# Weight mask moved from the weight-splitting stage to the stage-1 PSUM evacuation, with buffers, semaphores and engine roles rearranged to match

A Trainium2 kernel in raw Bass, reviewed for correctness before it was run.

## The reference

~~~python
import numpy as np
import jax
import jax.numpy as jnp
def _softmax(x, axis=-1):
    return jax.nn.softmax(x, axis=axis)
def _gelu(x):
    return jax.nn.gelu(x, approximate=True)
def _silu(x):
    return jax.nn.silu(x)
def _sigmoid(x):
    return jax.nn.sigmoid(x)
def _layernorm(x, axis=-1, eps=1e-05):
    m = jnp.mean(x, axis=axis, keepdims=True)
    v = jnp.var(x, axis=axis, keepdims=True)
    return (x - m) / jnp.sqrt(v + eps)
def _scatter_add(tgt, idx, src, axis=0):
    return tgt.at[idx].add(src)
def _segment_sum(src, seg, n):
    return jax.ops.segment_sum(src, seg, n)
kernel_name = 'mk_cond_resid_d1_seqx_r2_b8e4bc'
def setup_inputs(seed: int=0):
    np.random.seed(seed)
    _w = jnp.asarray
    def _rec_inputs():
        import jax
        import jax.numpy as jnp
        _rk = jax.random.key(seed)
        x = 7.22e-05 + 1 * jax.random.normal(jax.random.fold_in(_rk, 1), (128, 128, 512), jnp.float32)
        _lenS = 128 - jax.random.randint(jax.random.fold_in(_rk, 7), (128,), 0, max(1, 128 // 4) + 1, jnp.int32)
        _lenS2 = 128 - jax.random.randint(jax.random.fold_in(_rk, 8), (128,), 0, max(1, 128 // 4) + 1, jnp.int32)
        cond_8 = jax.random.uniform(jax.random.fold_in(_rk, 11), (128, 8), jnp.float32, 0.0, 0.999837)
        return (x, cond_8)
    x, cond_8 = _rec_inputs()
    def _L0_cond_setup():
        import jax, jax.numpy as jnp
        import numpy as np
        key = jax.random.key(seed)
        k1, k2, k3, k4, k5 = jax.random.split(key, 5)
        B, N, T, O, G = (32, 128, 512, 512, 8)
        x = jax.random.normal(k1, (B, N, T), dtype=jnp.float32)
        y = jax.random.uniform(k2, (B, G), dtype=jnp.float32)
        weight = jax.random.normal(k3, (G, O, T), dtype=jnp.float32) * (1.0 / np.sqrt(T))
        mask = jax.random.uniform(k4, (O, T), dtype=jnp.float32)
        bias = jax.random.normal(k5, (O,), dtype=jnp.float32)
        return {'x': x, 'y': y, 'weight': weight, 'mask': mask, 'bias': bias}
    _L0_cond_all = _L0_cond_setup()
    _L0_cond_in = {k: v for k, v in _L0_cond_all.items() if k in ('weight', 'mask', 'bias')}
    del _L0_cond_all
    return {'x': x, 'cond_8': cond_8, 'L0_cond_weight': _L0_cond_in['weight'], 'L0_cond_mask': _L0_cond_in['mask'], 'L0_cond_bias': _L0_cond_in['bias']}
def reference(x, cond_8, L0_cond_weight, L0_cond_mask, L0_cond_bias):
    import jax
    import jax.numpy as jnp
    def _L0_cond_ref(x, y, weight, mask, bias):
        import jax, jax.numpy as jnp
        import numpy as np
        masked_w = weight * mask[None, :, :]
        w_bot = jnp.einsum('bg,got->bot', y, masked_w)
        return jnp.einsum('bnt,bot->bno', x, w_bot) + bias
    x = x + _L0_cond_ref(x, cond_8, L0_cond_weight, L0_cond_mask, L0_cond_bias)
    return x
_drawn_inputs = setup_inputs
def setup_inputs(seed=0):
    import zlib
    import numpy as np
    out = dict(_drawn_inputs(seed))
    spreads = {}
    factors = {}
    for name, (base, spread) in spreads.items():
        noise = np.random.default_rng([zlib.crc32(name.encode()), seed]).standard_normal(out[name].shape)
        drawn = base * np.exp(spread * noise) if base else spread * noise
        out[name] = jnp.asarray(drawn.astype(out[name].dtype))
    for name, factor in factors.items():
        out[name] = (out[name] * factor).astype(out[name].dtype)
    return out
~~~

## The kernel before

This version passed the check below.

~~~python
import concourse.bass as bass
from concourse import mybir
from contextlib import ExitStack
NB, NN, NT, NO, NG = 128, 128, 512, 512, 8
P = 128
BB = 32
BATCHES = NB // BB
SLICE = 128
SLICES = NO // SLICE
KT = NT // P
OJ = 2
OG = 8
CO = OG * OJ
CS = SLICE // CO
ROWS = NG * OJ
TWICE = ((0, (0, 1)), (1, (0, 1)))
ONCE = ((0, 2), (2, 0))
PROD = 6
KROWS = PROD * ROWS
BANK = 512
CW = OG * P
LC = 2
RING = 4
GB = BANK // NN
GROUPS = BB // GB
UNITS = BATCHES * SLICES
CHUNKS = KT * CS
BURST = CHUNKS // GROUPS
PIECES = SLICES * KT
HW = CW // 2
HALVES = 2 * PIECES
EARLY = 14
RAW = (5, 3)
PARTS = (6, 3)
MASKS = RING
MROW = 96
START = 6
EACH = 3
S1B = 4
S2B = 2
MB = 2
Y_STEPS = 5 + 3 * OJ
X_AT = [2 + 17 * g // 10 for g in range(GROUPS)]
def cond_resid_kernel(nc: bass.Bass, x, w, mask, y, bias, spread, pick, out, scratch):
    fp32 = mybir.dt.float32
    bf16 = mybir.dt.bfloat16
    ALU = mybir.AluOpType
    ACT = mybir.ActivationFunctionType
    assert HW == BANK and BB * OJ * OG == BANK and BURST == S1B and KROWS <= MROW and MROW + CS * OJ <= P
    tasks = []
    halves = iter(range(HALVES + 2))
    def prepare(n):
        for _ in range(n):
            h = next(halves, None)
            if h is not None:
                tasks.extend((kind, j) for kind, j in (("store", h - 2), ("mask", h), ("split", h - 1))
                             if 0 <= j < HALVES)
    prepare(START)
    for k in range(KT):
        tasks += [("s1", c) for c in range(k * CS, (k + 1) * CS)]
        prepare(EACH)
    for g in range(UNITS * GROUPS):
        if g + GROUPS < UNITS * GROUPS:
            tasks += [("s1", (g + GROUPS) * BURST + c) for c in range(BURST)]
        prepare(1)
        tasks.append(("s2", g))
    ctx = ExitStack()
    with ctx:
        def sb(name, shape, dt):
            return ctx.enter_context(nc.sbuf_tensor(name, shape, dt))
        def sem(name):
            return ctx.enter_context(nc.semaphore(name))
        WB = KT * BB * SLICE
        wbot = [sb(f"wbot{i}", [P, WB], fp32) for i in range(2)]
        xs = sb("xs", [P, BB, KT, NN], fp32)
        wring = sb("wring", [P, RING, LC * CW], bf16)
        mask_sb = [wring[MROW:MROW + CS * OJ, i, :].bitcast(fp32) for i in range(MASKS)]
        small = sb("small", [P, NB * OJ], bf16)
        ydiag = small[0:KROWS, :].rearrange("p (b o) -> p b o", o=OJ)
        spread_sb = small[MROW:MROW + CS * OJ, :].bitcast(fp32)
        bias_sb = sb("bias_sb", [P, SLICES], fp32)
        def wtile(u):
            return wbot[u % 2][:, :].rearrange("p (k b o) -> p k b o", k=KT, b=BB)
        def staged(g):
            u, gg = divmod(g, GROUPS)
            return wtile(u)[:, KT - 1, gg * GB:(gg + 1) * GB, :]
        room = [WB // 2]
        def early(words):
            room[0] += words
            assert room[0] <= WB
            return wbot[1][:, room[0] - words:room[0]]
        raw = ([early(HW) for _ in range(RAW[0])],
               [sb(f"raw{i}", [P, HW], fp32)[:, :] for i in range(RAW[1])])
        parts = ([early(3 * HW // 2).bitcast(bf16).rearrange("p (j c) -> p j c", j=3) for _ in range(PARTS[0])],
                 [sb(f"parts{i}", [P, 3, HW], bf16)[:, :, :] for i in range(PARTS[1])])
        def slot(ring, h):
            late = h >= EARLY
            h0 = EARLY if late else 0
            n = len(ring[late])
            return ring[late][(h - h0) % n], h - n if h - n >= h0 else None
        y_rep = wbot[0][0:KROWS, 0:NB]
        y_rest = wbot[0][0:KROWS, NB:2 * NB]
        y_sum = wbot[0][0:KROWS, 2 * NB:4 * NB].rearrange("p (o b) -> p o b", o=OJ)
        pick_sb = wbot[0][0:KROWS, 7 * NB:7 * NB + 3 * OJ]
        y_bf = [wbot[0][0:KROWS, (4 + i) * NB:(4 + i) * NB + NB // 2].bitcast(bf16) for i in range(3)]
        ps1 = [ctx.enter_context(nc.psum_tensor(f"ps1_{i}", [P, BANK], fp32)) for i in range(S1B)]
        ps2 = [ctx.enter_context(nc.psum_tensor(f"ps2_{i}", [P, BANK], fp32)) for i in range(S2B)]
        psm = [ctx.enter_context(nc.psum_tensor(f"psm_{i}", [P, BANK], fp32)) for i in range(MB)]
        s_const = sem("s_const")
        s_raw = [sem(f"s_raw{i}") for i in range(RAW[0] + RAW[1])]
        s_mask = [sem(f"s_mask{i}") for i in range(MASKS)]
        s_mrep = sem("s_mrep")
        s_masked = sem("s_masked")
        s_w1 = sem("s_w1")
        s_rest = sem("s_rest")
        s_w2 = sem("s_w2")
        s_w3 = sem("s_w3")
        s_scr = [sem(f"s_scr{i}") for i in range(HALVES)]
        s_y = sem("s_y")
        s_wring = [sem(f"s_wring{i}") for i in range(RING)]
        s_s1 = sem("s_s1")
        s_eva = sem("s_eva")
        s_evd = sem("s_evd")
        s_x = [sem(f"s_x{i}") for i in range(GROUPS)]
        s_s2 = sem("s_s2")
        s_o = sem("s_o")
        s_out = [sem(f"s_out{i}") for i in range(2)]
        block = ctx.enter_context(nc.Block())
        def scratch_written(eng, h):
            eng.wait_ge(s_scr[h], 16)
        def raw_loaded(eng, h):
            late = h >= EARLY
            h0 = EARLY if late else 0
            i, turn = (h - h0) % RAW[late], (h - h0) // RAW[late]
            eng.wait_ge(s_raw[i + (RAW[0] if late else 0)], 16 * (turn + 1))
        def load_raw(eng, h):
            dst, before = slot(raw, h)
            if before is not None:
                eng.wait_ge(s_w3, before + 1)
            late = h >= EARLY
            i = (h - (EARLY if late else 0)) % RAW[late] + (RAW[0] if late else 0)
            eng.dma_start(dst, w[h // 2, :, h % 2 * HW:(h % 2 + 1) * HW]).then_inc(s_raw[i], 16)
            piece = h // 2
            if h % 2 == 0:
                if piece >= MASKS:
                    eng.wait_ge(s_mrep, 2 * (piece - MASKS + 1))
                eng.dma_start(mask_sb[piece % MASKS], mask[piece]).then_inc(s_mask[piece % MASKS], 16)
        def evacuated(eng, chunks):
            if chunks > 0:
                eng.wait_ge(s_eva, (chunks + 1) // 2)
            if chunks > 1:
                eng.wait_ge(s_evd, chunks // 2)
        def evacuate(eng, n):
            u, c = divmod(n, CHUNKS)
            k, c = divmod(c, CS)
            eng.wait_ge(s_s1, n + 1)
            if u >= 2:
                eng.wait_ge(s_s2, GROUPS * (u - 1))
                if k == KT - 1:
                    eng.wait_ge(s_out[u % 2], 16 * GROUPS * (u // 2))
            if u == 1 and k == KT // 2 and c < 2:
                for h in range(EARLY):
                    scratch_written(eng, h)
            dst = wtile(u)[:, k, :, c * CO:(c + 1) * CO].rearrange("p b (g o) -> p g b o", o=OJ)
            src = ps1[n % S1B][:, :].rearrange("p (g b o) -> p g b o", g=OG, o=OJ)
            if n % 2 == 0:
                eng.activation(dst, src, ACT.Copy).then_inc(s_eva, 1)
            else:
                eng.tensor_copy(dst, src).then_inc(s_evd, 1)
        @block.sync
        def _(eng):
            for at in range(0, KROWS, 2 * ROWS):
                eng.dma_start(y_rep[at:at + 2 * ROWS, :],
                              bass.AP(tensor=y.tensor, offset=y.offset,
                                      ap=[[NB, NG], [0, 2 * OJ], [1, NB]])).then_inc(s_const, 16)
            eng.dma_start(pick_sb, pick).then_inc(s_const, 16)
            eng.dma_start(spread_sb, spread).then_inc(s_const, 16)
            eng.dma_start(bias_sb[:, :], bias).then_inc(s_const, 16)
            def load_chunks(m):
                if m * LC >= UNITS * CHUNKS:
                    return
                u, c = divmod(m * LC, CHUNKS)
                k, c = divmod(c, CS)
                piece = (u % SLICES) * KT + k
                if u < SLICES:
                    scratch_written(eng, 2 * piece)
                    scratch_written(eng, 2 * piece + 1)
                if m >= RING:
                    eng.wait_ge(s_s1, (m - RING + 1) * LC)
                at, row = scratch[piece, 0, c:c + LC, :], CS * CW
                twice = bass.AP(tensor=at.tensor, offset=at.offset,
                                ap=[[row, 2 * ROWS], [0, 2], [1, LC * CW]])
                once = bass.AP(tensor=at.tensor, offset=at.offset,
                               ap=[[row, ROWS], [2 * ROWS * row, 2], [1, LC * CW]])
                eng.dma_start(wring[0:4 * ROWS, m % RING, :], twice).then_inc(s_wring[m % RING], 16)
                eng.dma_start(wring[4 * ROWS:KROWS, m % RING, :], once).then_inc(s_wring[m % RING], 16)
            def load_x(batch, g):
                if batch:
                    eng.wait_ge(s_o, (SLICES * batch - 1) * GROUPS + g + 1)
                eng.dma_start(xs[:, g * GB:(g + 1) * GB, :, :], x[batch, :, g * GB:(g + 1) * GB, :, :])\
                   .then_inc(s_x[g], 16)
            for m in range(RING - 1):
                load_chunks(m)
            for kind, i in tasks:
                if kind == "s1":
                    if i % LC == 0:
                        load_chunks(i // LC + RING - 1)
                    if i < CHUNKS and i % (CHUNKS // 2) == CHUNKS // 2 - 1:
                        load_x(0, i // (CHUNKS // 2))
                if kind == "s2":
                    if i < GROUPS - 2:
                        load_x(0, i + 2)
                    for batch in range(1, BATCHES):
                        at = i - (batch * SLICES - 1) * GROUPS
                        if at in X_AT:
                            load_x(batch, X_AT.index(at))
        @block.gpsimd
        def _(eng):
            for kind, h in tasks:
                if kind == "split":
                    src, to = slot(raw, h)[0], slot(parts, h)[0]
                    eng.wait_ge(s_rest, h + 1)
                    eng.wait_ge(s_w2, h + 1)
                    eng.tensor_tensor(to[:, 2, :], src, to[:, 1, :], ALU.subtract).then_inc(s_w3, 1)
        @block.scalar
        def _(eng):
            def store_out(g):
                u, gg = divmod(g, GROUPS)
                eng.wait_ge(s_o, g + 1)
                eng.dma_start(out[u, :, gg * GB:(gg + 1) * GB, :], staged(g)).then_inc(s_out[u % 2], 16)
            for h in range(RAW[0]):
                load_raw(eng, h)
            loaded = RAW[0]
            for kind, i in tasks:
                if kind == "mask":
                    to, before = slot(parts, i)
                    if before is not None:
                        scratch_written(eng, before)
                    eng.wait_ge(s_masked, i + 1)
                    eng.activation(to[:, 0, :], slot(raw, i)[0], ACT.Copy).then_inc(s_w1, 1)
                if kind == "split":
                    eng.wait_ge(s_rest, i + 1)
                    eng.activation(slot(parts, i)[0][:, 1, :], slot(raw, i)[0], ACT.Copy).then_inc(s_w2, 1)
                if kind == "store":
                    eng.wait_ge(s_w3, i + 1)
                    eng.dma_start(scratch[i // 2].rearrange("j p c -> p j c")[:, :, i % 2 * HW:(i % 2 + 1) * HW],
                                  slot(parts, i)[0]).then_inc(s_scr[i], 16)
                    while loaded < HALVES and (slot(raw, loaded)[1] is None or slot(raw, loaded)[1] <= i):
                        load_raw(eng, loaded)
                        loaded += 1
                if kind == "s1" and i % 2 == 0:
                    if i == 0:
                        eng.wait_ge(s_y, Y_STEPS)
                    evacuate(eng, i)
                if kind == "s2" and i:
                    store_out(i - 1)
            store_out(UNITS * GROUPS - 1)
            for i in range(2):
                eng.wait_ge(s_out[i], 16 * GROUPS * (UNITS // 2))
            for h in range(HALVES):
                scratch_written(eng, h)
        @block.vector
        def _(eng):
            steps = [0]
            def step(ins):
                steps[0] += 1
                ins.then_inc(s_y, 1)
                eng.wait_ge(s_y, steps[0])
            eng.wait_ge(s_const, 16 * 6)
            step(eng.tensor_copy(y_bf[0], y_rep))
            step(eng.tensor_tensor(y_rest, y_rep, y_bf[0], ALU.subtract))
            step(eng.tensor_copy(y_bf[1], y_rest))
            step(eng.tensor_tensor(y_rest, y_rest, y_bf[1], ALU.subtract))
            step(eng.tensor_copy(y_bf[2], y_rest))
            for o in range(OJ):
                step(eng.tensor_scalar(y_sum[:, o, :], y_bf[0], pick_sb[:, o:o + 1], None, ALU.mult))
                step(eng.scalar_tensor_tensor(out=y_sum[:, o, :], in0=y_bf[1],
                                              scalar=pick_sb[:, OJ + o:OJ + o + 1],
                                              in1=y_sum[:, o, :], op0=ALU.mult, op1=ALU.add))
                step(eng.scalar_tensor_tensor(out=ydiag[:, :, o], in0=y_bf[2],
                                              scalar=pick_sb[:, 2 * OJ + o:2 * OJ + o + 1],
                                              in1=y_sum[:, o, :], op0=ALU.mult, op1=ALU.add))
            assert steps[0] == Y_STEPS
            for kind, i in tasks:
                if kind == "mask":
                    src = slot(raw, i)[0]
                    raw_loaded(eng, i)
                    eng.wait_ge(s_mrep, i + 1)
                    eng.tensor_tensor(src, psm[i % MB][:, :], src, ALU.mult).then_inc(s_masked, 1)
                if kind == "split":
                    src = slot(raw, i)[0]
                    eng.wait_ge(s_masked, i + 1)
                    eng.wait_ge(s_w1, i + 1)
                    eng.tensor_tensor(src, src, slot(parts, i)[0][:, 0, :], ALU.subtract).then_inc(s_rest, 1)
                if kind == "s1" and i % 2 == 1:
                    evacuate(eng, i)
                if kind == "s2":
                    u, gg = divmod(i, GROUPS)
                    sl = u % SLICES
                    eng.wait_ge(s_s2, i + 1)
                    eng.scalar_tensor_tensor(
                        out=staged(i), in0=ps2[i % S2B][:, :].rearrange("p (b n) -> p b n", b=GB),
                        scalar=bias_sb[:, sl:sl + 1], in1=xs[:, gg * GB:(gg + 1) * GB, sl, :],
                        op0=ALU.add, op1=ALU.add).then_inc(s_o, 1)
        @block.tensor
        def _(eng):
            eng.wait_ge(s_const, 16 * 6)
            for kind, i in tasks:
                if kind == "mask":
                    piece = i // 2
                    eng.wait_ge(s_mask[piece % MASKS], 16 * (piece // MASKS + 1))
                    if i >= MB:
                        eng.wait_ge(s_masked, i - MB + 1)
                    eng.matmul(psm[i % MB][:, :], spread_sb,
                               mask_sb[piece % MASKS][:, i % 2 * HW:(i % 2 + 1) * HW],
                               start=True, stop=True).then_inc(s_mrep, 1)
                if kind == "s1":
                    m, batch = i // LC, i // CHUNKS // SLICES
                    if i == 0:
                        eng.wait_ge(s_y, Y_STEPS)
                    if i % LC == 0:
                        eng.wait_ge(s_wring[m % RING], 32 * (m // RING + 1))
                    evacuated(eng, i - S1B + 1)
                    for og in range(OG):
                        cols, row = BB * OJ, (i % LC) * CW + og * P
                        ins = eng.matmul(ps1[i % S1B][:, og * cols:(og + 1) * cols],
                                         wring[0:KROWS, m % RING, row:row + P],
                                         ydiag[:, batch * BB:(batch + 1) * BB, :]
                                         .rearrange("p b o -> p (b o)"), start=True, stop=True)
                    ins.then_inc(s_s1, 1)
                if kind == "s2":
                    u, gg = divmod(i, GROUPS)
                    if gg == 0:
                        evacuated(eng, (u + 1) * CHUNKS)
                    eng.wait_ge(s_x[gg], 16 * (u // SLICES + 1))
                    if i >= S2B:
                        eng.wait_ge(s_o, i - S2B + 1)
                    for b in range(GB):
                        for k in range(KT):
                            ins = eng.matmul(ps2[i % S2B][:, b * NN:(b + 1) * NN],
                                             wtile(u)[:, k, gg * GB + b, :], xs[:, gg * GB + b, k, :],
                                             start=(k == 0), stop=(k == KT - 1))
                    ins.then_inc(s_s2, 1)
def kernel(x, cond_8, L0_cond_weight, L0_cond_mask, L0_cond_bias):
    import numpy as np
    import concourse.bacc as bacc
    from concourse.bass_utils import run_bass_kernel_spmd
    fp32 = mybir.dt.float32
    nc = bacc.Bacc("TRN2", target_bir_lowering=False, num_devices=1, dynamic_dma_scratch_size=64)
    a = {
        "x": np.asarray(x).reshape(BATCHES, BB, NN, KT, P).transpose(0, 4, 1, 3, 2),
        "w": np.asarray(L0_cond_weight).reshape(NG, SLICES, CS, OG, OJ, KT, P)
        .transpose(1, 5, 0, 4, 2, 3, 6).reshape(PIECES, P, CW),
        "mask": np.asarray(L0_cond_mask).reshape(SLICES, CS, OG, OJ, KT, P)
        .transpose(0, 4, 3, 1, 2, 5).reshape(PIECES, CS * OJ, CW),
        "y": np.asarray(cond_8).T,
        "bias": np.asarray(L0_cond_bias).reshape(SLICES, SLICE).T,
    }
    a["spread"] = np.tile(np.eye(CS * OJ, dtype=np.float32), (1, NG))
    pick = np.zeros((KROWS, 3, OJ), np.float32)
    for r in range(ROWS):
        for w_part, y_parts in TWICE:
            for d, y_part in enumerate(y_parts):
                pick[(w_part * ROWS + r) * 2 + d, y_part, r % OJ] = 1
        for d, (_, y_part) in enumerate(ONCE):
            pick[4 * ROWS + r * 2 + d, y_part, r % OJ] = 1
    a["pick"] = pick.reshape(KROWS, 3 * OJ)
    arrays, aps = {}, {}
    for name, v in a.items():
        arrays[f"in_{name}"] = v = np.ascontiguousarray(v)
        aps[name] = nc.dram_tensor(f"in_{name}", v.shape, mybir.dt.from_np(v.dtype), kind="ExternalInput").ap()
    out = nc.dram_tensor("out", (UNITS, SLICE, BB, NN), fp32, kind="ExternalOutput").ap()
    scratch = nc.dram_tensor("w_parts", (PIECES, 3, P, CW), mybir.dt.bfloat16, kind="Internal").ap()
    cond_resid_kernel(nc, aps["x"], aps["w"], aps["mask"], aps["y"], aps["bias"], aps["spread"], aps["pick"],
                      out, scratch)
    r = run_bass_kernel_spmd(nc, [arrays], core_ids=[0])
    got = r.results[0]["out"].reshape(BATCHES, SLICES, SLICE, BB, NN)
    return np.ascontiguousarray(got.transpose(0, 3, 4, 1, 2)).reshape(NB, NN, NO)
~~~

## The change

The mask does not depend on the condition index, so it can multiply the combined weights once they are summed instead of every raw weight. The change drops the PE replication of the mask and splits the unmasked weights into three bf16 parts. VectorE now evacuates each stage-1 bank with one `tensor_tensor` that multiplies by a broadcast mask tile, reloaded in two halves per unit. The two freed PSUM banks go to stage 2, and ScalarE no longer evacuates.

~~~diff
--- before.py
+++ after.py
@@ -28,33 +28,31 @@
 BURST = CHUNKS // GROUPS
 PIECES = SLICES * KT
 HW = CW // 2
 HALVES = 2 * PIECES
-EARLY = 14
-RAW = (5, 3)
+EARLY = 12
+RAW = (5, 2)
 PARTS = (6, 3)
-MASKS = RING
-MROW = 96
+MK = 2
 START = 6
-EACH = 3
+EACH = 2
 S1B = 4
-S2B = 2
-MB = 2
+S2B = 4
 Y_STEPS = 5 + 3 * OJ
 X_AT = [2 + 17 * g // 10 for g in range(GROUPS)]
-def cond_resid_kernel(nc: bass.Bass, x, w, mask, y, bias, spread, pick, out, scratch):
+def cond_resid_kernel(nc: bass.Bass, x, w, mask, y, bias, pick, out, scratch):
     fp32 = mybir.dt.float32
     bf16 = mybir.dt.bfloat16
     ALU = mybir.AluOpType
     ACT = mybir.ActivationFunctionType
-    assert HW == BANK and BB * OJ * OG == BANK and BURST == S1B and KROWS <= MROW and MROW + CS * OJ <= P
+    assert HW == BANK and BB * OJ * OG == BANK and BURST == S1B
     tasks = []
     halves = iter(range(HALVES + 2))
     def prepare(n):
         for _ in range(n):
             h = next(halves, None)
             if h is not None:
-                tasks.extend((kind, j) for kind, j in (("store", h - 2), ("mask", h), ("split", h - 1))
+                tasks.extend((kind, j) for kind, j in (("store", h - 2), ("first", h), ("rest", h - 1))
                              if 0 <= j < HALVES)
     prepare(START)
     for k in range(KT):
         tasks += [("s1", c) for c in range(k * CS, (k + 1) * CS)]
@@ -72,13 +70,11 @@
             return ctx.enter_context(nc.semaphore(name))
         WB = KT * BB * SLICE
         wbot = [sb(f"wbot{i}", [P, WB], fp32) for i in range(2)]
         xs = sb("xs", [P, BB, KT, NN], fp32)
-        wring = sb("wring", [P, RING, LC * CW], bf16)
-        mask_sb = [wring[MROW:MROW + CS * OJ, i, :].bitcast(fp32) for i in range(MASKS)]
-        small = sb("small", [P, NB * OJ], bf16)
-        ydiag = small[0:KROWS, :].rearrange("p (b o) -> p b o", o=OJ)
-        spread_sb = small[MROW:MROW + CS * OJ, :].bitcast(fp32)
+        wring = sb("wring", [KROWS, RING, LC * CW], bf16)
+        ydiag = sb("ydiag", [KROWS, NB, OJ], bf16)
+        mask_sb = sb("mask_sb", [P, KT, SLICE], fp32)
         bias_sb = sb("bias_sb", [P, SLICES], fp32)
         def wtile(u):
             return wbot[u % 2][:, :].rearrange("p (k b o) -> p k b o", k=KT, b=BB)
         def staged(g):
@@ -104,24 +100,20 @@
         pick_sb = wbot[0][0:KROWS, 7 * NB:7 * NB + 3 * OJ]
         y_bf = [wbot[0][0:KROWS, (4 + i) * NB:(4 + i) * NB + NB // 2].bitcast(bf16) for i in range(3)]
         ps1 = [ctx.enter_context(nc.psum_tensor(f"ps1_{i}", [P, BANK], fp32)) for i in range(S1B)]
         ps2 = [ctx.enter_context(nc.psum_tensor(f"ps2_{i}", [P, BANK], fp32)) for i in range(S2B)]
-        psm = [ctx.enter_context(nc.psum_tensor(f"psm_{i}", [P, BANK], fp32)) for i in range(MB)]
         s_const = sem("s_const")
         s_raw = [sem(f"s_raw{i}") for i in range(RAW[0] + RAW[1])]
-        s_mask = [sem(f"s_mask{i}") for i in range(MASKS)]
-        s_mrep = sem("s_mrep")
-        s_masked = sem("s_masked")
+        s_mask = [sem(f"s_mask{i}") for i in range(KT // MK)]
         s_w1 = sem("s_w1")
         s_rest = sem("s_rest")
         s_w2 = sem("s_w2")
         s_w3 = sem("s_w3")
         s_scr = [sem(f"s_scr{i}") for i in range(HALVES)]
         s_y = sem("s_y")
         s_wring = [sem(f"s_wring{i}") for i in range(RING)]
         s_s1 = sem("s_s1")
-        s_eva = sem("s_eva")
-        s_evd = sem("s_evd")
+        s_ev = sem("s_ev")
         s_x = [sem(f"s_x{i}") for i in range(GROUPS)]
         s_s2 = sem("s_s2")
         s_o = sem("s_o")
         s_out = [sem(f"s_out{i}") for i in range(2)]
@@ -139,43 +131,22 @@
                 eng.wait_ge(s_w3, before + 1)
             late = h >= EARLY
             i = (h - (EARLY if late else 0)) % RAW[late] + (RAW[0] if late else 0)
             eng.dma_start(dst, w[h // 2, :, h % 2 * HW:(h % 2 + 1) * HW]).then_inc(s_raw[i], 16)
-            piece = h // 2
-            if h % 2 == 0:
-                if piece >= MASKS:
-                    eng.wait_ge(s_mrep, 2 * (piece - MASKS + 1))
-                eng.dma_start(mask_sb[piece % MASKS], mask[piece]).then_inc(s_mask[piece % MASKS], 16)
-        def evacuated(eng, chunks):
-            if chunks > 0:
-                eng.wait_ge(s_eva, (chunks + 1) // 2)
-            if chunks > 1:
-                eng.wait_ge(s_evd, chunks // 2)
-        def evacuate(eng, n):
-            u, c = divmod(n, CHUNKS)
-            k, c = divmod(c, CS)
-            eng.wait_ge(s_s1, n + 1)
-            if u >= 2:
-                eng.wait_ge(s_s2, GROUPS * (u - 1))
-                if k == KT - 1:
-                    eng.wait_ge(s_out[u % 2], 16 * GROUPS * (u // 2))
-            if u == 1 and k == KT // 2 and c < 2:
-                for h in range(EARLY):
-                    scratch_written(eng, h)
-            dst = wtile(u)[:, k, :, c * CO:(c + 1) * CO].rearrange("p b (g o) -> p g b o", o=OJ)
-            src = ps1[n % S1B][:, :].rearrange("p (g b o) -> p g b o", g=OG, o=OJ)
-            if n % 2 == 0:
-                eng.activation(dst, src, ACT.Copy).then_inc(s_eva, 1)
-            else:
-                eng.tensor_copy(dst, src).then_inc(s_evd, 1)
         @block.sync
         def _(eng):
+            def load_mask(u, i):
+                if u:
+                    eng.wait_ge(s_ev, (u - 1) * CHUNKS + (i + 1) * MK * CS)
+                eng.dma_start(mask_sb[:, i * MK:(i + 1) * MK, :], mask[u % SLICES, :, i * MK:(i + 1) * MK, :])\
+                   .then_inc(s_mask[i], 16)
             for at in range(0, KROWS, 2 * ROWS):
                 eng.dma_start(y_rep[at:at + 2 * ROWS, :],
                               bass.AP(tensor=y.tensor, offset=y.offset,
                                       ap=[[NB, NG], [0, 2 * OJ], [1, NB]])).then_inc(s_const, 16)
             eng.dma_start(pick_sb, pick).then_inc(s_const, 16)
-            eng.dma_start(spread_sb, spread).then_inc(s_const, 16)
+            load_mask(0, 0)
+            load_mask(0, 1)
             eng.dma_start(bias_sb[:, :], bias).then_inc(s_const, 16)
             def load_chunks(m):
                 if m * LC >= UNITS * CHUNKS:
                     return
@@ -204,8 +175,10 @@
             for kind, i in tasks:
                 if kind == "s1":
                     if i % LC == 0:
                         load_chunks(i // LC + RING - 1)
+                    if i >= MK * CS and i % (MK * CS) == BURST:
+                        load_mask(*divmod(i // (MK * CS) - 1 + KT // MK, KT // MK))
                     if i < CHUNKS and i % (CHUNKS // 2) == CHUNKS // 2 - 1:
                         load_x(0, i // (CHUNKS // 2))
                 if kind == "s2":
                     if i < GROUPS - 2:
@@ -216,9 +189,9 @@
                             load_x(batch, X_AT.index(at))
         @block.gpsimd
         def _(eng):
             for kind, h in tasks:
-                if kind == "split":
+                if kind == "rest":
                     src, to = slot(raw, h)[0], slot(parts, h)[0]
                     eng.wait_ge(s_rest, h + 1)
                     eng.wait_ge(s_w2, h + 1)
                     eng.tensor_tensor(to[:, 2, :], src, to[:, 1, :], ALU.subtract).then_inc(s_w3, 1)
@@ -231,15 +204,15 @@
             for h in range(RAW[0]):
                 load_raw(eng, h)
             loaded = RAW[0]
             for kind, i in tasks:
-                if kind == "mask":
+                if kind == "first":
                     to, before = slot(parts, i)
                     if before is not None:
                         scratch_written(eng, before)
-                    eng.wait_ge(s_masked, i + 1)
+                    raw_loaded(eng, i)
                     eng.activation(to[:, 0, :], slot(raw, i)[0], ACT.Copy).then_inc(s_w1, 1)
-                if kind == "split":
+                if kind == "rest":
                     eng.wait_ge(s_rest, i + 1)
                     eng.activation(slot(parts, i)[0][:, 1, :], slot(raw, i)[0], ACT.Copy).then_inc(s_w2, 1)
                 if kind == "store":
                     eng.wait_ge(s_w3, i + 1)
@@ -247,12 +220,8 @@
                                   slot(parts, i)[0]).then_inc(s_scr[i], 16)
                     while loaded < HALVES and (slot(raw, loaded)[1] is None or slot(raw, loaded)[1] <= i):
                         load_raw(eng, loaded)
                         loaded += 1
-                if kind == "s1" and i % 2 == 0:
-                    if i == 0:
-                        eng.wait_ge(s_y, Y_STEPS)
-                    evacuate(eng, i)
                 if kind == "s2" and i:
                     store_out(i - 1)
             store_out(UNITS * GROUPS - 1)
             for i in range(2):
@@ -265,9 +234,9 @@
             def step(ins):
                 steps[0] += 1
                 ins.then_inc(s_y, 1)
                 eng.wait_ge(s_y, steps[0])
-            eng.wait_ge(s_const, 16 * 6)
+            eng.wait_ge(s_const, 16 * 5)
             step(eng.tensor_copy(y_bf[0], y_rep))
             step(eng.tensor_tensor(y_rest, y_rep, y_bf[0], ALU.subtract))
             step(eng.tensor_copy(y_bf[1], y_rest))
             step(eng.tensor_tensor(y_rest, y_rest, y_bf[1], ALU.subtract))
@@ -281,20 +250,31 @@
                                               scalar=pick_sb[:, 2 * OJ + o:2 * OJ + o + 1],
                                               in1=y_sum[:, o, :], op0=ALU.mult, op1=ALU.add))
             assert steps[0] == Y_STEPS
             for kind, i in tasks:
-                if kind == "mask":
+                if kind == "rest":
                     src = slot(raw, i)[0]
                     raw_loaded(eng, i)
-                    eng.wait_ge(s_mrep, i + 1)
-                    eng.tensor_tensor(src, psm[i % MB][:, :], src, ALU.mult).then_inc(s_masked, 1)
-                if kind == "split":
-                    src = slot(raw, i)[0]
-                    eng.wait_ge(s_masked, i + 1)
                     eng.wait_ge(s_w1, i + 1)
                     eng.tensor_tensor(src, src, slot(parts, i)[0][:, 0, :], ALU.subtract).then_inc(s_rest, 1)
-                if kind == "s1" and i % 2 == 1:
-                    evacuate(eng, i)
+                if kind == "s1":
+                    u, c = divmod(i, CHUNKS)
+                    k, c = divmod(c, CS)
+                    eng.wait_ge(s_s1, i + 1)
+                    eng.wait_ge(s_mask[k // MK], 16 * (u + 1))
+                    if u >= 2 and k == KT - 1 and c == 0:
+                        eng.wait_ge(s_out[u % 2], 16 * GROUPS * (u // 2))
+                    if u >= 2 and k == 0 and c == 0:
+                        eng.wait_ge(s_s2, GROUPS * (u - 1))
+                    if u == 1 and k == KT // 2 and c == 0:
+                        for h in range(EARLY):
+                            scratch_written(eng, h)
+                    outs = slice(c * CO, (c + 1) * CO)
+                    m = mask_sb[:, k, outs].rearrange("p (g o) -> p g o", o=OJ)
+                    eng.tensor_tensor(
+                        wtile(u)[:, k, :, outs].rearrange("p b (g o) -> p g b o", o=OJ),
+                        ps1[i % S1B][:, :].rearrange("p (g b o) -> p g b o", g=OG, o=OJ),
+                        m.unsqueeze(2).to_broadcast([P, OG, BB, OJ]), ALU.mult).then_inc(s_ev, 1)
                 if kind == "s2":
                     u, gg = divmod(i, GROUPS)
                     sl = u % SLICES
                     eng.wait_ge(s_s2, i + 1)
@@ -303,25 +283,18 @@
                         scalar=bias_sb[:, sl:sl + 1], in1=xs[:, gg * GB:(gg + 1) * GB, sl, :],
                         op0=ALU.add, op1=ALU.add).then_inc(s_o, 1)
         @block.tensor
         def _(eng):
-            eng.wait_ge(s_const, 16 * 6)
+            eng.wait_ge(s_const, 16 * 5)
             for kind, i in tasks:
-                if kind == "mask":
-                    piece = i // 2
-                    eng.wait_ge(s_mask[piece % MASKS], 16 * (piece // MASKS + 1))
-                    if i >= MB:
-                        eng.wait_ge(s_masked, i - MB + 1)
-                    eng.matmul(psm[i % MB][:, :], spread_sb,
-                               mask_sb[piece % MASKS][:, i % 2 * HW:(i % 2 + 1) * HW],
-                               start=True, stop=True).then_inc(s_mrep, 1)
                 if kind == "s1":
                     m, batch = i // LC, i // CHUNKS // SLICES
                     if i == 0:
                         eng.wait_ge(s_y, Y_STEPS)
                     if i % LC == 0:
                         eng.wait_ge(s_wring[m % RING], 32 * (m // RING + 1))
-                    evacuated(eng, i - S1B + 1)
+                    if i >= S1B:
+                        eng.wait_ge(s_ev, i - S1B + 1)
                     for og in range(OG):
                         cols, row = BB * OJ, (i % LC) * CW + og * P
                         ins = eng.matmul(ps1[i % S1B][:, og * cols:(og + 1) * cols],
                                          wring[0:KROWS, m % RING, row:row + P],
@@ -330,9 +303,9 @@
                     ins.then_inc(s_s1, 1)
                 if kind == "s2":
                     u, gg = divmod(i, GROUPS)
                     if gg == 0:
-                        evacuated(eng, (u + 1) * CHUNKS)
+                        eng.wait_ge(s_ev, (u + 1) * CHUNKS)
                     eng.wait_ge(s_x[gg], 16 * (u // SLICES + 1))
                     if i >= S2B:
                         eng.wait_ge(s_o, i - S2B + 1)
                     for b in range(GB):
@@ -350,14 +323,12 @@
     a = {
         "x": np.asarray(x).reshape(BATCHES, BB, NN, KT, P).transpose(0, 4, 1, 3, 2),
         "w": np.asarray(L0_cond_weight).reshape(NG, SLICES, CS, OG, OJ, KT, P)
         .transpose(1, 5, 0, 4, 2, 3, 6).reshape(PIECES, P, CW),
-        "mask": np.asarray(L0_cond_mask).reshape(SLICES, CS, OG, OJ, KT, P)
-        .transpose(0, 4, 3, 1, 2, 5).reshape(PIECES, CS * OJ, CW),
+        "mask": np.asarray(L0_cond_mask).reshape(SLICES, SLICE, KT, P).transpose(0, 3, 2, 1),
         "y": np.asarray(cond_8).T,
         "bias": np.asarray(L0_cond_bias).reshape(SLICES, SLICE).T,
     }
-    a["spread"] = np.tile(np.eye(CS * OJ, dtype=np.float32), (1, NG))
     pick = np.zeros((KROWS, 3, OJ), np.float32)
     for r in range(ROWS):
         for w_part, y_parts in TWICE:
             for d, y_part in enumerate(y_parts):
@@ -370,9 +341,9 @@
         arrays[f"in_{name}"] = v = np.ascontiguousarray(v)
         aps[name] = nc.dram_tensor(f"in_{name}", v.shape, mybir.dt.from_np(v.dtype), kind="ExternalInput").ap()
     out = nc.dram_tensor("out", (UNITS, SLICE, BB, NN), fp32, kind="ExternalOutput").ap()
     scratch = nc.dram_tensor("w_parts", (PIECES, 3, P, CW), mybir.dt.bfloat16, kind="Internal").ap()
-    cond_resid_kernel(nc, aps["x"], aps["w"], aps["mask"], aps["y"], aps["bias"], aps["spread"], aps["pick"],
+    cond_resid_kernel(nc, aps["x"], aps["w"], aps["mask"], aps["y"], aps["bias"], aps["pick"],
                       out, scratch)
     r = run_bass_kernel_spmd(nc, [arrays], core_ids=[0])
     got = r.results[0]["out"].reshape(BATCHES, SLICES, SLICE, BB, NN)
     return np.ascontiguousarray(got.transpose(0, 3, 4, 1, 2)).reshape(NB, NN, NO)
~~~

## The check

The check is the build for the chip, then a run in the instruction-level simulator with its race detector on. The run must end, and the outputs must be finite and agree with the reference within bounds. The ways it can end:

A. it passes
B. a data race: two accesses to the same memory (SBUF, PSUM or DRAM) that nothing orders, a PSUM bank conflict among them
C. a semaphore race: a wait that different increments can meet, or an increment or clear that is not ordered with a wait and can change what the wait sees
D. deadlock or hang: instructions wait on each other for ever, whether the build finds the cycle, the simulator stops, or the run times out
E. NaN or inf turns up in an output or on the way
F. wrong values: finite, but they differ from the reference by more than the check allows
G. a read of memory that was never written or still holds another tile's data, or an access out of bounds
H. the build refuses the kernel: no space, an operand or instruction that the hardware rules do not allow, or a check of the builder such as low-precision accumulation
I. the chip stops the program with an error

## The review, before the run

**Space.** `mask_sb` costs 2 KiB per partition and one late `raw` tile of 2 KiB is gone. `ydiag` is 512 bytes, as `small` was. The SBUF total stays about 223.5 KiB, which already fitted. PSUM is 4 + 4 banks, where it was 4 + 2 + 2. The early buffers take 5·512 + 6·768 = 7168 words of the 8192 in the upper half of `wbot[1]`.

**Mask tile.** Sync writes it and VectorE reads it.
- At `i = 16q + 4` the sync stream loads index `q + 1` and waits `s_ev >= 16q`. That half was last read by chunks 16(q−1) to 16q−1, so the overwrite is ordered.
- VectorE waits `s_mask[k // MK] >= 16 * (u + 1)`, and each half is loaded once per unit. The counts agree.
- The preceding `load_chunks` waits `s_s1 >= 16q + 4`, which already implies `s_ev >= 16q`. The mask wait adds no new blocking.

**Least trusted place.** At `i = 500`, `divmod(32, 2)` gives `load_mask(16, 0)`, a unit that does not exist. The source index is `16 % 4 = 0`, so it is in bounds. It waits `s_ev >= 496`, after the last read of that half and after every wait on `s_mask[0]`. Nobody reads the data or waits for the final increment to 272. It is harmless unless the check objects to an unobserved DMA at the end.

**Stage-1 banks.** Tensor waits `s_ev >= i - S1B + 1`, and VectorE waits `s_s1 >= i + 1`. A single counter suffices because one in-order engine evacuates.

**`wbot` reuse.**
- VectorE waits only at `c == 0`, and later chunks follow on the same engine.
- For `u >= 2` it waits for `s_s2` at `k == 0` and `s_out` at `k == KT - 1`, which is where `staged` lives.
- For unit 1 at `k == 2` it waits for all 12 early scratch stores. A finished store implies that all work on its raw and parts slots is done.
- The y scratch in `wbot[0]` is used by VectorE, with each step awaited before chunk 0 is evacuated.

**Raw and parts rings.**
- ScalarE `first` now waits `raw_loaded`. VectorE subtracts in place after `s_w1`, and ScalarE and GpSimd read after `s_rest`.
- A raw reload waits `s_w3 >= before + 1`, and `s_w3` follows `s_w2`. A parts slot waits for its store.
- With two late raw slots, store `h-2` issues load `h` immediately before `first h`. This is slow but not circular.

**Deadlock.** The load for piece `pp` is issued at `i = 8pp - 6`.
- `EACH = 2` still puts the needed stores ahead. Piece 2 needs stores 4 and 5, which precede chunk 8, while the load comes at `i = 10`.
- In the steady loop the load falls in `g = 2pp - 10`, and store `2pp + 1` in `g = 2pp - 11`.
- x loads, output stores and the `s_o` waits advance in the same task order on all engines.

**Counts.** `s_const` has three y loads, pick and bias, so `16 * 5` is right. No name of the removed mask path survives.

**Layout and numerics.** The mask becomes `[slice, t, k, o]`, and chunk column `c*16 + g*2 + o` matches the weight's `(CS, OG, OJ)` order. Pulling the mask out of the sum over g is exact algebra, and the multiply is fp32. The three-part bf16 split and six products are unchanged.

**Operands.** The mask broadcast and the output each need three free dimensions. The Trainium skill's page on DVE scalar operands and state gives `tensor_tensor` three 3-D patterns, and the SBUF page counts partitions separately, so it fits. Only one tensor input is in PSUM, as its PSUM page requires. `unsqueeze(2).to_broadcast` is new here and is a small build risk.

**Stage 2.** `s_o >= i - S2B + 1` with four banks is consistent.

Chances: A 79%, B 4%, C 4%, D 3%, E 1%, F 3%, G 1%, H 4%, I 1%.
Forecast: A

## The result

The version passed the check.

## Why

The pass came with the race detector on, so it agrees with the orderings below. The slips named here were not run.

**Mask tile.** Sync overwrites half `i` only after `eng.wait_ge(s_ev, (u - 1) * CHUNKS + (i + 1) * MK * CS)`. At `i = 16q + 4` that is `s_ev >= 16q`, just past the last chunk that read the half. VectorE reads after `eng.wait_ge(s_mask[k // MK], 16 * (u + 1))`. That half's previous load had already been awaited by the chunks that raised `s_ev`, so two loads of one half are never in flight together. The `load_chunks` call just before it waits `s_s1 >= 16q + 4`, which already implies `s_ev >= 16q`, so a mask wait smaller by one chunk would not alone have let the DMA overwrite a column block still being read.

**The extra load.** At `i = 500` the call is `load_mask(16, 0)`. The source index `u % SLICES` is 0, and the wait `s_ev >= 496` lies after every read of half 0 and every wait on `s_mask[0]`. Without the `% SLICES`, the source index would have been out of bounds. The check accepted this DMA, although no engine waits for its own last increment.

**One evacuating engine.** `s_ev` is raised only by VectorE, so its value names exactly which chunks are done. `eng.wait_ge(s_ev, i - S1B + 1)` therefore protects each `ps1` bank. It also makes a wait at `c == 0` enough, since later chunks follow on the same engine. Had ScalarE kept the even chunks, one shared counter would not have said which engine was behind. In the version before, ScalarE made its own waits on `s_s2`, `s_out` and `s_scr` for its chunks.

**Early buffers in `wbot[1]`.** They start at word 8192, which is where `k = 2` starts. Unit 1 waits at `k == KT // 2` for all 12 early stores, and each store waits for `s_w3`. The sync stream also waits for stores 0 to 13 before it loads the weights of that chunk (piece 6), so the chain through `s_wring` and `s_s1` gives the same order.

**Raw ring.** ScalarE's first cast now waits `raw_loaded(eng, i)` in place of `s_masked`. VectorE's in-place subtract waits `s_w1`, and a reload waits `s_w3`. With `RAW[1] = 2`, store 12 issues load 14 just before `("first", 14)`. With one late slot, load 13 would wait for store 12, while ScalarE's code has `("first", 13)` before that store. ScalarE would wait at `first` for a load that only its own later store could issue, and would hang.

**Lead of the stores.** With `START = 6` and `EACH = 2`, stores 0 to 11 precede the group loop, and group `g` adds store `12 + g`. Piece `pp` is requested in group `2pp - 10` for `pp >= 5`, and its last store comes in group `2pp - 11` (for piece 5, just before the group loop). The margin is one group.

**Layout.** Stage 1 puts t on partitions and columns in order g, b, o. The mask is stored as t, k, o, and `m.unsqueeze(2).to_broadcast([P, OG, BB, OJ])` repeats it over b only. Column `c * 16 + g * 2 + o` agrees with the weight's `(CS, OG, OJ)` order. The mask does not depend on the condition index, so moving it past the sum changes only rounding.

**Space.** Removing two `psm` banks pays for two `ps2` banks, eight in all. Dropping one late raw tile pays for the 2 KiB `mask_sb`. Keeping either old buffer would have exceeded the space.

**Not settled.** No error size is shown, so how the numerical margin changed is unknown. No time is shown, so whether the change is faster is unknown. The run does not show which wait was close to blocking.

## On a chip

A simulator pass leaves open the speed on a chip. Nothing shown settles it.

## The review in hindsight

The forecast was right. The deciding steps were the arithmetic on the mask reload, `s_ev >= 16q` against the last reader, and the count that put each piece's last store one group ahead of its load. It also found the surplus load at `i = 500`, checked its source index and its waits, and judged it harmless unless the check objected, which it did not.

Of the late raw ring, "This is slow but not circular" rested on the right order from `prepare`: store `h - 2`, then `first h`. The review did not add that two slots are therefore the fewest that work. The word "slow" has no timing behind it.

## What to carry to other kernels

When work moves from two engines to one, count again what each semaphore value means: before reading a count as a list of finished chunks, check that its increments come in a known order, as from one in-order engine. When a ring shrinks, find where the reload is issued in its engine's own code order and check that it comes before that engine's first wait for the reloaded data. When a prefetch index runs past the last trip, check the source index, the wait, any later reader, and whether anything waits for the transfer before the program ends. Before moving a factor out of a sum, check that it does not depend on the summed index; the rounding still changes.
